# A change to a kernel

A Trainium2 kernel in Tile. Each change is traced through the code before it is run; then its result is given, and at the end why.

## The inputs

The reference program's inputs, by name, type and shape:

~~~text
x: float32 [64, 256, 320]
ctx_2048: float32 [64, 77, 512]
fside_S_0: float32 [256]
L0_xattn_Wq: float32 [320, 320]
L0_xattn_Wk: float32 [320, 512]
L0_xattn_Wv: float32 [320, 512]
L0_xattn_Wk_ip: float32 [320, 512]
L0_xattn_Wv_ip: float32 [320, 512]
L0_xattn_Wo: float32 [320, 320]
L0_xattn_bo: float32 [320]
L1_xattn_W_q: float32 [320, 320]
L1_xattn_W_k: float32 [512, 320]
L1_xattn_W_v: float32 [512, 320]
L1_xattn_W_k_ip: float32 [512, 320]
L1_xattn_W_v_ip: float32 [512, 320]
L1_xattn_W_out: float32 [320, 320]
L1_xattn_b_out: float32 [320]
~~~

## The kernel

This version passes the check below.

~~~python
from contextlib import ExitStack
import concourse.bass as bass
import concourse.tile as tile
from concourse import mybir
from concourse.masks import make_identity
from concourse._compat import with_exitstack
F32 = mybir.dt.float32
AF = mybir.ActivationFunctionType
ALU = mybir.AluOpType
AX = mybir.AxisListType
PSUM = bass.MemoryType.PSUM
H = 20
D = 16
C = 320
E = 512
S = 256
T = 77
NIP = 4
TT = T - NIP
P = 128
KE = E // P
PAD = 32
CP = H * PAD
HALF = 64
GV = T + D + 1
M = 64
GR = GV - M
R0, R1 = T - M, TT - M
QR = 32
SLOTS = H + 4
UNITS = (((0, 0), (0, 1), (1, 0), (1, 1), (2, 0)), ((2, 0), (0, 0), (0, 1), (1, 0), (1, 1)))
BU = len(UNITS[0])
PLACES = (16, 0, 24, 8, 32)
HT = H - 4
NU = 2 * BU
LAG = NU + 3
SCALE = D**-0.5
SEM = 0.5
EPS = 1e-12
def keep_order(tc, first):
    before = {}
    kept = {mybir.EngineType.PE, mybir.EngineType.Activation, mybir.EngineType.DVE, mybir.EngineType.Pool}
    for n, ins in enumerate(list(tc.nc.cur_bb.bb.instructions)):
        if ins.engine not in kept and not (ins.engine == mybir.EngineType.SP and n < first):
            continue
        if ins.engine in before:
            tc.add_manual_dep(
                ins, before[ins.engine].name,
                mybir.DependencyInfo(mybir.DependencyClass.NoSync, mybir.DependencyReason.DATA),
                reason="keep_order",
            )
        before[ins.engine] = ins
@with_exitstack
def tile_two_cross_attentions(ctx: ExitStack, tc: tile.TileContext, a: dict, out: bass.AP):
    nc = tc.nc
    x_in, c_in, cip_in = a["x"], a["ctx"], a["ctx_ip"]
    NB = x_in.shape[1] // S
    NP = NB // 2
    S2 = 2 * S
    const = ctx.enter_context(tc.tile_pool(name="const", bufs=1))
    big = ctx.enter_context(tc.tile_pool(name="big", bufs=2))
    sp = ctx.enter_context(tc.tile_pool(name="sp", bufs=2))
    small = ctx.enter_context(tc.tile_pool(name="small", bufs=4))
    psc = ctx.enter_context(tc.tile_pool(name="psc", bufs=1, space=PSUM))
    dram = ctx.enter_context(tc.tile_pool(name="dram", bufs=1, space=bass.MemoryType.DRAM))
    ptr = ctx.enter_context(tc.tile_pool(name="ptr", bufs=2, space=PSUM))
    pms = ctx.enter_context(tc.tile_pool(name="pms", bufs=2, space=PSUM))
    def load_chan(name, queue):
        w = const.tile([P, 4, C], F32, tag=name, name=name)
        nc.vector.memset(w[HALF:, 2, :], 0.0)
        nc.vector.memset(w[:HALF, 3, :], 0.0)
        queue.dma_start(w[:, :2, :], a[name][: 2 * P, :].rearrange("(i p) c -> p i c", p=P))
        for b in range(2):
            queue.dma_start(w[b * HALF : (b + 1) * HALF, 2 + b, :], a[name][2 * P :, :])
        return w
    def load_out(name, queue):
        w = const.tile([P, 4, C], F32, tag=name, name=name)
        nc.vector.memset(w[HALF:, 2, :], 0.0)
        nc.vector.memset(w[:HALF, 3, :], 0.0)
        rows = a[name].rearrange("(h d) c -> h d c", d=PAD)[:, :D, :]
        for i in range(2):
            queue.dma_start(w[:, i, :], rows[8 * i : 8 * i + 8])
        for b in range(2):
            queue.dma_start(w[b * HALF : (b + 1) * HALF, 2 + b, :], rows[HT:])
        return w
    def load_ctx_weight(name, queue, into=None):
        w = const.tile([P, KE, C], F32, tag=name, name=name) if into is None else into
        queue.dma_start(w, a[name].rearrange("(k p) c -> p k c", p=P))
        return w
    def load_bias(name, queue):
        w = const.tile([P, 3], F32, tag=name, name=name)
        queue.dma_start(w[:, :2], a[name][: 2 * P, :].rearrange("(i p) o -> p (i o)", p=P))
        for b in range(2):
            queue.dma_start(w[b * HALF : (b + 1) * HALF, 2:], a[name][2 * P :, :])
        return w
    cts, xts = {}, {}
    def load_context(p):
        ct = cts[p] = big.tile([P, KE, 2, T], F32, tag="ct", name=f"ct{p}", bufs=3)
        nc.sync.dma_start(
            ct.rearrange("p k b t -> p k (b t)"),
            c_in[:, 2 * p * T : 2 * (p + 1) * T].rearrange("(k p) t -> p k t", p=P),
        )
    def channels(tag, name, bufs):
        t = big.tile([P, 2 * S2 + S], F32, tag=tag, name=name, bufs=bufs)
        return t[:, : 2 * S2].rearrange("p (i t) -> p i t", i=2), t[:, 2 * S2 :]
    def load_x(p, queue=nc.sync):
        main, last = xts[p] = channels("x", f"x{p}", 4)
        t0 = p * S2
        queue.dma_start(main, x_in[: 2 * P, t0 : t0 + S2].rearrange("(i p) t -> p i t", p=P))
        for b in range(2):
            queue.dma_start(last[b * HALF : (b + 1) * HALF, :], x_in[2 * P :, t0 + b * S : t0 + (b + 1) * S])
    wv, wq, wo, bo = [None] * 2, [None] * 2, [None] * 2, [None] * 2
    cfs = {}
    def load_rows(i):
        r0 = i * P
        n = min(P, NB * T - r0)
        cf = cfs[i] = sp.tile([P, KE, P], F32, tag="cf", name=f"cf{i}")
        nc.sync.dma_start(cf[:, :, :n], c_in[:, r0 : r0 + n].rearrange("(k p) t -> p k t", p=P))
    def key_columns(l, c0, c1):
        return a[f"wk{l}"].rearrange("(k p) c -> p k c", p=P)[:, :, c0:c1]
    wk = [const.tile([P, KE, 2 * P], F32, tag=f"wk{l}", name=f"wk{l}") for l in range(2)]
    wk_last = const.tile([P, KE, P], F32, tag="wk_last", name="wk_last")
    nc.sync.dma_start(wk[0][:, :, :P], key_columns(0, 0, P))
    load_context(0)
    nc.sync.dma_start(wk[0][:, :, P:], key_columns(0, P, 2 * P))
    for l in range(2):
        nc.sync.dma_start(wk_last[:, :, l * HALF : (l + 1) * HALF], key_columns(l, 2 * P, C))
    wq[0] = load_chan("wq0", nc.scalar)
    load_x(0, nc.scalar)
    load_rows(0)
    wv[0], wv[1] = load_ctx_weight("wv0", nc.sync), load_ctx_weight("wv1", nc.sync)
    load_rows(1)
    nc.sync.dma_start(wk[1], key_columns(1, 0, 2 * P))
    wkip = big.tile([P, KE, C], F32, tag="x", name="wkip", bufs=4)
    wvip = big.tile([P, KE, C], F32, tag="x", name="wvip", bufs=4)
    cip = big.tile([P, 2 * S2 + S], F32, tag="aT1", name="cip", bufs=1)
    cip = cip[:, : KE * NIP * NB].rearrange("p (k t) -> p k t", k=KE)
    smask = const.tile([P, 2], F32, tag="smask", name="smask")
    def load_more(g):
        queue = nc.sync
        if g == 1:
            queue.dma_start(cip, cip_in.rearrange("(k p) t -> p k t", p=P))
            load_ctx_weight("wkip1", queue, wkip)
        elif g == 3:
            load_ctx_weight("wvip1", queue, wvip)
        elif g == 5:
            wo[0], bo[0] = load_out("wo0", queue), load_bias("bo0", queue)
        elif g == 6:
            wq[1] = load_chan("wq1", queue)
        elif g == 8:
            wo[1], bo[1] = load_out("wo1", queue), load_bias("bo1", queue)
            queue.dma_start(smask, a["smask"])
    ident = const.tile([P, P], F32, tag="ident", name="ident")
    make_identity(nc, ident)
    ones = const.tile([P, P], F32, tag="ones", name="ones")
    nc.vector.memset(ones, 1.0)
    def blocks(name, rows, n, width):
        m = const.tile([P, n], F32, tag=name, name=name)
        nc.gpsimd.memset(m, 1.0)
        nc.gpsimd.affine_select(
            out=m[:rows], in_=m[:rows], pattern=[[-width, n]], compare_op=ALU.is_ge,
            fill=0.0, base=0, channel_multiplier=1,
        )
        nc.gpsimd.affine_select(
            out=m[:rows], in_=m[:rows], pattern=[[width, n]], compare_op=ALU.is_ge,
            fill=0.0, base=width - 1, channel_multiplier=-1,
        )
        return m
    head_mask = blocks("head_mask", P, 8, D)
    for n in (4, 2):
        nc.gpsimd.tensor_add(head_mask[:, :n], head_mask[:, :n], head_mask[:, n : 2 * n])
    ip_mask = blocks("ip_mask", HT * NIP, HT, NIP)
    half = blocks("half", P, 2, M)
    rest0 = blocks("rest0", 8 * R0, 8, R0)
    rest1 = const.tile([P, 4, 2], F32, tag="rest1", name="rest1")
    nc.gpsimd.memset(rest1, 1.0)
    for sign in (1, -1):
        nc.gpsimd.affine_select(
            out=rest1, in_=rest1, pattern=[[-sign * QR, 4], [-sign * R1, 2]], compare_op=ALU.is_ge,
            fill=0.0, base=0 if sign > 0 else R1 - 1, channel_multiplier=sign,
        )
    for n in (2, 1):
        nc.gpsimd.tensor_add(rest1[:, :n], rest1[:, :n], rest1[:, n : 2 * n])
    rest1 = rest1[:, 0]
    gv = [const.tile([P, 3, 4, GV], F32, tag=f"gv{b}", name=f"gv{b}") for b in range(2)]
    gr = [const.tile([P, 3, 2, GR], F32, tag=f"gr{b}", name=f"gr{b}") for b in range(2)]
    for b in range(2):
        nc.vector.memset(gv[b][:, :, :, GV - 1 :], 1.0)
        nc.vector.memset(gr[b], 0.0)
        nc.gpsimd.tensor_copy(
            gr[b][:, :, :, GR - 1 :], rest1.unsqueeze(1).unsqueeze(3).broadcast_to([P, 3, 2, 1])
        )
    v_rest = [const.tile([P, C], F32, tag=f"v_rest{b}", name=f"v_rest{b}") for b in range(2)]
    g_rest = [const.tile([P, R0], F32, tag=f"g_rest{b}", name=f"g_rest{b}") for b in range(2)]
    for t in (*v_rest, *g_rest):
        nc.vector.memset(t, 0.0)
    parts1 = [const.tile([P, 5, 2, M], F32, tag=f"parts1{i}", name=f"parts1{i}") for i in range(3)]
    for t in parts1:
        nc.vector.memset(t[:, 4], 0.0)
    vip_rows = dram.tile([NIP * NB, C], F32, tag="vip_rows", name="vip_rows")
    v_rows = {}
    kipT = const.tile([P, 3, NIP * NB], F32, tag="kipT", name="kipT")
    rip = const.tile([P, NIP * NB], F32, tag="rip", name="rip")
    def image_keys(i):
        ps = pms.tile([P, 512], F32, tag="ms", name=f"kip_ps{i}")
        for k in range(KE):
            for r0, r1 in ((0, P),) if i < 2 else ((0, HALF), (HALF, P)):
                nc.tensor.matmul(
                    ps[r0:r1, : NIP * NB], wkip[:, k, i * P : min((i + 1) * P, C)], cip[:, k, :],
                    start=(k == 0), stop=(k == KE - 1),
                )
        nc.scalar.copy(kipT[:, i, :], ps[:, : NIP * NB])
    def image_rows():
        for r0 in range(0, NIP * NB, P):
            n = min(P, NIP * NB - r0)
            ps = pms.tile([P, 512], F32, tag="ms", name=f"vip_ps{r0}")
            for k in range(KE):
                nc.tensor.matmul(
                    ps[:n, :C], cip[:, k, r0 : r0 + n], wvip[:, k, :], start=(k == 0), stop=(k == KE - 1)
                )
            rows = small.tile([P, C], F32, tag="vm", name=f"vip_rows{r0}", bufs=1)
            nc.scalar.copy(rows[:n], ps[:n, :C])
            nc.sync.dma_start(vip_rows[r0 : r0 + n, :], rows[:n])
    def image_norms():
        sq = wkip.rearrange("p k c -> p (k c)")[:, : KE * NIP * NB].rearrange("p (k t) -> p k t", k=KE)
        nc.vector.tensor_mul(sq, cip, cip)
        ps = pms.tile([P, 512], F32, tag="ms", name="ss_ps")
        for k in range(KE):
            nc.tensor.matmul(ps[:, : NIP * NB], ones, sq[:, k, :], start=(k == 0), stop=(k == KE - 1))
        nc.vector.tensor_scalar_max(rip, ps[:, : NIP * NB], EPS * EPS)
        nc.scalar.activation(rip, rip, AF.Sqrt)
        nc.vector.reciprocal(rip, rip)
    kTs, kbds, qs, vips, aTs = {}, {}, {}, {}, {}
    def keys(l, p, i):
        nt = (T, TT)[l]
        if i == 0:
            kTs[l] = big.tile([P, 2, 2, T], F32, tag=f"kT{l}", name=f"kT{l}_{p}", bufs=1)
        ps = pms.tile([P, 512], F32, tag="ms", name=f"k_ps{l}_{p}_{i}")
        pv = ps[:, : 2 * nt].rearrange("p (b t) -> p b t", b=2)
        for k in range(KE):
            nc.tensor.matmul(
                pv, wk[l][:, k, i * P : (i + 1) * P], cts[p][:, k, :, :nt], start=(k == 0), stop=(k == KE - 1)
            )
        nc.scalar.copy(kTs[l][:, i, :, :nt], pv)
    def last_keys(p):
        ps = pms.tile([P, 512], F32, tag="ms", name=f"kl_ps{p}")
        pv = ps[:, : 2 * T].rearrange("p (b t) -> p b t", b=2)
        for k in range(KE):
            nc.tensor.matmul(pv, wk_last[:, k, :], cts[p][:, k], start=(k == 0), stop=(k == KE - 1))
        for l in range(2):
            nt = (T, TT)[l]
            kl = kls[l, p] = big.tile([P, 2, T], F32, tag=f"kl{l}", name=f"kl{l}_{p}", bufs=1 + l)
            own, other = (slice(h * HALF, (h + 1) * HALF) for h in (l, 1 - l))
            nc.scalar.copy(kl[own, :, :nt], pv[own, :, :nt])
            nc.sync.dma_start(kl[other, :, :nt], kl[own, :, :nt])
    kls = {}
    def place_image_keys(p):
        k = kipT[:, :, 2 * p * NIP : 2 * (p + 1) * NIP].rearrange("p i (b t) -> p i b t", b=2)
        nc.gpsimd.tensor_copy(kTs[1][:, :, :, TT:], k[:, :2])
        nc.gpsimd.tensor_copy(kls[1, p][:, :, TT:], k[:, 2])
    def keys_by_head(l, p, b):
        kbd = kbds[l, b] = big.tile([P, 3, 2, T], F32, tag=f"kbd{l}", name=f"kbd{l}_{p}_{b}")
        for i, k in ((slice(0, 2), kTs[l][:, :, b, :]), (slice(2, 3), kls[l, p][:, b : b + 1, :])):
            full = [P, k.shape[1], 2, T]
            nc.gpsimd.tensor_tensor(
                kbd[:, i], k.unsqueeze(2).broadcast_to(full),
                head_mask[:, :2].unsqueeze(1).unsqueeze(3).broadcast_to(full), ALU.mult,
            )
    stage = {}
    def value_rows(i, l):
        n = min(P, NB * T - i * P)
        if l == 0:
            stage[i] = sp.tile([P, 2, C], F32, tag="vs", name=f"vs{i}", bufs=1)
        ps = pms.tile([P, 512], F32, tag="ms", name=f"v_ps{l}_{i}")
        for k in range(KE):
            nc.tensor.matmul(ps[:n, :C], cfs[i][:, k, :n], wv[l][:, k, :], start=(k == 0), stop=(k == KE - 1))
        nc.scalar.copy(stage[i][:n, l, :], ps[:n, :C])
        if l:
            v_rows[i] = dram.tile([P, 2, C], F32, tag="v_rows", name=f"v_rows{i}", bufs=8)
            nc.sync.dma_start(v_rows[i][:n], stage[i][:n])
            if (i + 2) * P < NB * T:
                load_rows(i + 2)
    def from_rows(to, l, p, b, t0, t1):
        r0 = (2 * p + b) * T
        at, end = r0 + t0, r0 + t1
        while at < end:
            i, r = divmod(at, P)
            n = min(P - r, end - at)
            o = at - r0 - t0
            nc.sync.dma_start(to[o : o + n, :], v_rows[i][r : r + n, l, :])
            at += n
    v0s = {}
    fetched = {}
    def values(l, p, b):
        nt = (T, TT)[l]
        rem = nt - M
        vm = small.tile([P, C], F32, tag="vm", name=f"vm{l}_{p}_{b}", bufs=1)
        vr = v_rest[b] if l else small.tile([8 * rem, C], F32, tag="vr", name=f"vr{p}_{b}", bufs=1)
        for e in range(2):
            from_rows(vm[e * M : (e + 1) * M, :], l, p, b, 0, M)
        for i in range(8):
            r = i // 2 * QR + i % 2 * rem if l else i * rem
            from_rows(vr[r : r + rem, :], l, p, b, M, nt)
        fetched[l] = (vm, vr)
    def place_values(l, p, b):
        rem = (T, TT)[l] - M
        vm, vr = fetched[l]
        if l:
            for j in range(2):
                rows = slice(j * M, (j + 1) * M)
                for part in range(2):
                    nc.gpsimd.tensor_copy(
                        gv[b][rows, part, :, T : T + D].rearrange("p (e a) d -> p e a d", e=2),
                        vm[rows, 8 * D * part : 8 * D * (part + 1)].rearrange(
                            "p (a j e d) -> p j e a d", a=2, j=2, e=2
                        )[:, j],
                    )
                nc.gpsimd.tensor_copy(
                    gv[b][rows, 2, :, T : T + D].rearrange("p (e a) d -> p e a d", e=2),
                    vm[rows, HT * D + j * QR : HT * D + (j + 1) * QR]
                    .rearrange("p (e d) -> p e d", e=2).unsqueeze(2).broadcast_to([M, 2, 2, D]),
                )
            for r in range(4):
                rows = slice(r * QR, (r + 1) * QR)
                full = [QR, 2, 2, D]
                nc.gpsimd.tensor_tensor(
                    gr[b][rows, :2, :, T - M : T - M + D],
                    vr[rows, : HT * D].rearrange("p (i r e d) -> p r i e d", i=2, r=4, e=2)[:, r],
                    rest1[rows].unsqueeze(1).unsqueeze(3).broadcast_to(full), ALU.mult,
                )
                c0 = HT * D + r % 2 * QR
                nc.gpsimd.tensor_tensor(
                    gr[b][rows, 2, :, T - M : T - M + D], vr[rows, c0 : c0 + QR].rearrange("p (e d) -> p e d", e=2),
                    rest1[rows].unsqueeze(2).broadcast_to([QR, 2, D]), ALU.mult,
                )
            return
        v0, vr0 = v0s[b] = (
            small.tile([P, H // 2, 2, D], F32, tag="v0", name=f"v0_{p}_{b}", bufs=2),
            small.tile([8 * rem, SLOTS, D], F32, tag="vr0", name=f"vr0_{p}_{b}", bufs=2),
        )
        nc.gpsimd.tensor_tensor(
            v0, vm.rearrange("p (j e d) -> p j e d", e=2, d=D),
            half.unsqueeze(1).unsqueeze(3).broadcast_to([P, H // 2, 2, D]), ALU.mult,
        )
        n = 8 * rem
        v = vr[:n].rearrange("p (h d) -> p h d", d=D)
        nc.gpsimd.tensor_tensor(
            vr0[:, :16].rearrange("p (i g) d -> p i g d", g=8),
            v[:, :16].rearrange("p (i g) d -> p i g d", g=8),
            rest0[:n].unsqueeze(1).unsqueeze(3).broadcast_to([n, 2, 8, D]), ALU.mult,
        )
        nc.gpsimd.tensor_tensor(
            vr0[:, 16:].rearrange("p (i g) d -> p i g d", g=4),
            v[:, 16:].unsqueeze(1).broadcast_to([n, 2, 4, D]),
            rest0[:n].rearrange("p (i g) -> p i g", g=4).unsqueeze(3).broadcast_to([n, 2, 4, D]), ALU.mult,
        )
    def image_values(p, b):
        n, r0 = HT * NIP, (2 * p + b) * NIP
        vip = vips[p, b] = big.tile([n, 2 * P], F32, tag="vip", name=f"vip{p}_{b}", bufs=3)
        for h in range(HT):
            nc.sync.dma_start(vip[h * NIP : (h + 1) * NIP, :], vip_rows[r0 : r0 + NIP, : 2 * P])
    def place_image_values(p, b):
        n, vip = HT * NIP, vips[p, b]
        v = vip.rearrange("p (h d) -> p h d", d=D)
        nc.gpsimd.tensor_tensor(v, v, ip_mask[:n].unsqueeze(2).broadcast_to([n, HT, D]), ALU.mult)
    def last_image_values(p, b):
        r0 = (2 * p + b) * NIP
        v = vips[p, b, "last"] = small.tile([P, NIP, HALF], F32, tag="vlast", name=f"vlast{p}_{b}", bufs=1)
        nc.sync.dma_start(v, vip_rows[r0 : r0 + NIP, 2 * P :].unsqueeze(0).broadcast_to([P, NIP, HALF]))
    grams = {}
    def gram(p, b):
        ct = cts[p]
        ps = pms.tile([P, 512], F32, tag="ms", name=f"g_ps{p}_{b}")
        for k in range(KE):
            nc.tensor.matmul(ps[:TT, :T], ct[:, k, b, :TT], ct[:, k, b, :], start=(k == 0), stop=(k == KE - 1))
        r = rip[:TT, (2 * p + b) * NIP : (2 * p + b + 1) * NIP]
        g = small.tile([P, T], F32, tag="gram", name=f"gram{p}_{b}", bufs=2)
        rows = small.tile([TT, R0], F32, tag="gram_rest", name=f"gram_rest{p}_{b}", bufs=2)
        nc.scalar.copy(g[:M, :M], ps[:M, :M])
        nc.scalar.copy(rows, ps[:TT, M:T])
        nc.gpsimd.tensor_mul(rows[:, R1:], rows[:, R1:], r)
        nc.gpsimd.tensor_scalar_mul(g[:M, M:TT], rows[:M, :R1], 2.0)
        nc.gpsimd.tensor_copy(g[:M, TT:], rows[:M, R1:])
        nc.sync.dma_start(g[M:, :], g[:M, :])
        gx = g_rest[b]
        for i in range(8):
            r0 = i // 2 * QR + i % 2 * R1
            nc.sync.dma_start(gx[r0 : r0 + R1, :], rows[M:TT, :])
        grams[b] = g
    def place_gram(b):
        g, gx = grams[b], g_rest[b]
        nc.gpsimd.tensor_copy(
            gv[b][:, :, :, :T], g.unsqueeze(1).unsqueeze(1).broadcast_to([P, 3, 4, T])
        )
        full = [P, 3, 2, R0]
        nc.gpsimd.tensor_tensor(
            gr[b][:, :, :, :R0], gx.unsqueeze(1).unsqueeze(1).broadcast_to(full),
            rest1.unsqueeze(1).unsqueeze(3).broadcast_to(full), ALU.mult,
        )
    def halves(name, w, src):
        main, last = src
        ps = [pms.tile([P, 2, S], F32, tag="ms", name=f"{name}_{b}") for b in range(2)]
        for b in range(2):
            for k in range(2):
                for m in range(2):
                    nc.tensor.matmul(
                        ps[b][:, m, :], w[:, k, m * P : (m + 1) * P], main[:, k, b * S : (b + 1) * S],
                        start=(k == 0 and m == 0), stop=False,
                    )
        def rest():
            for m in range(2):
                for b in range(2):
                    rows = slice(b * HALF, (b + 1) * HALF)
                    nc.tensor.matmul(
                        ps[b][:, m, :], w[rows, 2 + b, m * P : (m + 1) * P], last[rows, :],
                        start=False, stop=(m == 1),
                    )
            return ps
        return rest
    held = {}
    def last_queries(l, p):
        main, last = xts[p]
        ps = pms.tile([P, 512], F32, tag="ms", name=f"q_ps{l}_{p}_2")
        to = [ps[s * HALF : (s + 1) * HALF, :S].rearrange("p (b t) -> p b t", b=2) for s in range(2)]
        for i in range(2):
            for s in range(2):
                nc.tensor.matmul(
                    to[s], wq[l][:, i, C - HALF :],
                    main[:, i, :].rearrange("p (b s t) -> p b s t", b=2, s=2)[:, :, s, :],
                    start=(i == 0), stop=False,
                )
        def rest():
            for b in range(2):
                for s in range(2):
                    nc.tensor.matmul(
                        to[s][:, b, :], wq[l][:, 2 + b, C - HALF :], last[:, s * P : (s + 1) * P],
                        start=False, stop=(b == 1),
                    )
            q = qs[l, p, 2] = big.tile([P, 2, P], F32, tag=f"q{l}2", name=f"q{l}_{p}_2", bufs=1)
            nc.scalar.copy(q.rearrange("p b t -> p (b t)"), ps[:, :S])
        return rest
    def queries(l, p):
        rest = halves(f"q_ps{l}_{p}", wq[l], xts[p])
        def end():
            ps = rest()
            q = big.tile([P, 2, S2], F32, tag=f"q{l}", name=f"q{l}_{p}", bufs=2 - l)
            for m in range(2):
                qs[l, p, m] = q[:, m, :]
            return [lambda b=b: nc.scalar.copy(q[:, :, b * S : (b + 1) * S], ps[b]) for b in range(2)]
        held["q"] = end
    def project(l, p):
        rest = halves(f"o_ps{l}_{p}", wo[l], aTs[l, p])
        def end():
            ps = rest()
            def out_of(m):
                to = xts[p][0][:, m, :]
                for b in range(2):
                    t = to[:, b * S : (b + 1) * S]
                    nc.vector.scalar_tensor_tensor(t, ps[b][:, m, :], bo[l][:, m : m + 1], t, ALU.add, ALU.add)
                if l:
                    nc.sync.dma_start(out[m * P : (m + 1) * P, p * S2 : (p + 1) * S2], to)
            return [lambda m=m: out_of(m) for m in range(2)]
        held["o"] = end
    def project_last(l, p):
        (main, last), to = aTs[l, p], xts[p][1]
        ps = pms.tile([P, 512], F32, tag="ms", name=f"o_ps{l}_{p}_2")[:, :S]
        c0, t0 = 2 * P, p * S2
        for k in range(3):
            for b in range(2):
                nc.tensor.matmul(
                    ps[b * HALF : (b + 1) * HALF, :], wo[l][:, k + b * (k == 2), c0:],
                    main[:, k, b * S : (b + 1) * S] if k < 2 else last, start=(k == 0), stop=(k == 2),
                )
        nc.vector.scalar_tensor_tensor(to, ps, bo[l][:, 2:], to, ALU.add, ALU.add)
        if l:
            for b in range(2):
                nc.sync.dma_start(out[c0:, t0 + b * S : t0 + (b + 1) * S], to[b * HALF : (b + 1) * HALF, :])
    stats = {}
    ws, pts = {}, {}
    def eight(t, u):
        return t[:, PLACES[u] : PLACES[u] + 8].rearrange("p (r e) ... -> p r e ...", e=2)
    SEM0 = 4 * T
    def scores(ps, start, stop, l, p, b, u):
        part, s = UNITS[l][u]
        q, kbd, t0 = qs[l, p, part], kbds[l, b], b * S + s * P
        for r in range(4):
            rows = slice(r * QR, (r + 1) * QR)
            nc.tensor.matmul(
                ps[:, r, 2 * T * l : 2 * T * (l + 1)], q[rows, b, :] if part == 2 else q[rows, t0 : t0 + P],
                kbd[rows, part].rearrange("p e t -> p (e t)"), start=start, stop=stop,
            )
    def shifted(ps, l, p, b, u):
        nt = (T, TT)[l]
        name = f"{l}_{p}_{b}{u}"
        if l and u == 0:
            stats[p, b] = (
                small.tile([P, 2 * H, NIP], F32, tag="att", name=f"att{p}_{b}", bufs=3),
                big.tile([P, 2 * H, NIP + D + 1], F32, tag="sums", name=f"sums{p}_{b}", bufs=3),
                small.tile([P, 2 * H], F32, tag="nrm", name=f"nrm{p}_{b}", bufs=3),
            )
        sc = ps[:, :, 2 * T * l : 2 * T * (l + 1)].rearrange("p r (e t) -> p r e t", t=T)
        mx = small.tile([P, 4, 2], F32, tag="mx", name=f"mx{name}")
        nc.vector.tensor_reduce(mx, sc[:, :, :, :nt], AX.X, ALU.max)
        w = ws[l] = sp.tile([P, 4, 2, T], F32, tag=f"w{l}", name=f"w{name}", bufs=2 - l)
        nc.vector.tensor_tensor(
            w, sc, mx.unsqueeze(3).broadcast_to([P, 4, 2, T]), ALU.subtract
        )
    def exponential(l, g, p, b, u):
        w = ws[l]
        if not l:
            nc.scalar.activation(w, w, AF.Exp, scale=SCALE)
            return
        two = ws[l] = parts1[g % 3]
        nc.scalar.activation(two[:, :4].rearrange("p (e a) j t -> p (a j) e t", e=2), w[:, :, :, :M], AF.Exp, scale=SCALE)
        nc.scalar.activation(
            rests(two), w[:, :, :, M:TT], AF.Exp, scale=SCALE
        )
        nc.gpsimd.tensor_copy(eight(stats[p, b][0], u), w[:, :, :, TT:])
    def rests(two):
        r = two[:, 4].rearrange("p j (a c) -> p (j a) c", c=QR)
        return r[:, :, : 2 * R1].rearrange("p r (e t) -> p r e t", e=2)
    def normalize(g):
        w = ws[0]
        sm = small.tile([P, 4, 2], F32, tag="sm", name=f"sm{g}")
        nc.vector.tensor_reduce(sm, w, AX.X, ALU.add)
        nc.vector.reciprocal(sm, sm)
        two = ws[0] = sp.tile([P, 8 * T], F32, tag="parts0", name=f"parts0_{g}")
        w, sm = (t.rearrange("p j g ... -> p (j g) ...") for t in (w, sm))
        for t0, t1 in ((0, M), (M, T)):
            nc.gpsimd.tensor_tensor(
                two[:, 8 * t0 : 8 * t1].rearrange("p (h t) -> p h t", h=8), w[:, :, t0:t1],
                sm.unsqueeze(2).broadcast_to([P, 8, t1 - t0]), ALU.mult,
            )
    def transposed(l, p, b, u, w):
        n = P if l else 8 * R0
        part, s = UNITS[l][u]
        flat = w.rearrange("p i j t -> p (i j t)") if l else w
        ps = ptr.tile([P, 4, P], F32, tag="tr", name=f"tr{l}_{p}_{b}{u}")
        pr = ptr.tile([P, 4, P], F32, tag="tr", name=f"rtr{l}_{p}_{b}{u}")
        for i in range(4):
            nc.tensor.transpose(ps[:, i, :], flat[:, i * P : (i + 1) * P], ident)
        nc.tensor.transpose(pr[:n, 0, :], flat[:, 4 * P : 4 * P + n], ident)
        if l:
            pts[1] = (
                sp.tile([P, 4, P], F32, tag="pt1", name=f"pt1_{p}_{b}_{u}"),
                sp.tile([n, P], F32, tag="pr1", name=f"pr1_{p}_{b}_{u}"),
            )
            nc.scalar.copy(pts[1][0], ps)
            nc.scalar.copy(pts[1][1], pr[:n, 0, :])
            return
        if part == 2:
            pt, rt = pts[0, 2, b] = (
                sp.tile([P, 2, S], F32, tag="pt2", name=f"pt2_{p}_{b}"),
                sp.tile([n, P], F32, tag="pr2", name=f"pr2_{p}_{b}"),
            )
            nc.scalar.copy(
                pt.rearrange("p l (s t) -> p s l t", s=2), ps.rearrange("p (s l) t -> p s l t", s=2)
            )
            nc.scalar.copy(rt, pr[:n, 0, :])
            return
        if s == 0:
            pts[0, part] = (
                sp.tile([P, 4, S], F32, tag="pt0", name=f"pt0_{p}_{b}_{part}"),
                sp.tile([n, S], F32, tag="pr0", name=f"pr0_{p}_{b}_{part}"),
            )
        pt, rt = pts[0, part]
        nc.scalar.copy(pt[:, :, s * P : (s + 1) * P], ps)
        nc.scalar.copy(rt[:, s * P : (s + 1) * P], pr[:n, 0, :])
    def keep_busy(n, pool=ptr, tag="tr"):
        if n:
            ps = pool.tile([P, 4, P], F32, tag=tag, name=f"busy{len(busy)}")
            busy.append(n)
            for i in range(n):
                nc.tensor.transpose(ps[:, i % 4, :], ident, ident)
    busy = []
    def semantics(ps, start, stop, p, b, u, rows):
        part, _ = UNITS[1][u]
        pt, rt = rows
        for i in range(4):
            for j in range(2):
                half_rows = slice(j * M, (j + 1) * M)
                at = SEM0 + i // 2 * GV
                nc.tensor.matmul(
                    ps[:, i % 2 * 2 + j, at : at + GV], pt[half_rows, i, :], gv[b][half_rows, part, i, :],
                    start=start and i < 2, stop=False,
                )
        for r in range(4):
            quarter = slice(r * QR, (r + 1) * QR)
            nc.tensor.matmul(
                ps[:, r, SEM0 : SEM0 + 2 * GV].rearrange("p (e d) -> p e d", d=GV)[:, :, M:],
                rt[quarter, :], gr[b][quarter, part], start=False, stop=stop,
            )
    def by_block(ps):
        return ps[:, :, SEM0 : SEM0 + 2 * GV].rearrange("p r (e t) -> p r e t", t=GV)
    def weighted(ps, p, b, u, w):
        sm = by_block(ps)
        prod = sp.tile([P, 4, 2, TT], F32, tag="prod", name=f"prod{p}_{b}{u}", bufs=1)
        nc.vector.tensor_tensor(
            prod[:, :, :, :M], sm[:, :, :, :M], w[:, :4].rearrange("p (e a) j t -> p (a j) e t", e=2), ALU.mult
        )
        nc.vector.tensor_tensor(prod[:, :, :, M:], sm[:, :, :, M:TT], rests(w), ALU.mult)
        return prod
    def attend(p, b, part):
        if (0, p) not in aTs:
            aTs[0, p] = channels("aT0", f"aT0_{p}", 1)
        main, last = aTs[0, p]
        pool, tag = (pms, "ms") if b or part else (ptr, "tr")
        ps = pool.tile([P, 2, S], F32, tag=tag, name=f"pv{p}_{b}_{part}")
        both = b == 1 and part == 1
        def heads(to, b, pair, pt, start):
            nc.tensor.matmul(
                to, v0s[b][0][:, pair].rearrange("p e d -> p (e d)"), pt, start=start, stop=False
            )
        def rest(to, b, slot, rt, stop):
            nc.tensor.matmul(
                to, v0s[b][1][:, slot : slot + 2].rearrange("p e d -> p (e d)"), rt, start=False, stop=stop
            )
        rows = [slice(j * PAD, (j + 1) * PAD) for j in range(4)]
        pt, rt = pts[0, part]
        for j in range(4):
            heads(ps[rows[j], 0, :], b, 4 * part + j, pt[:, j, :], True)
        for j in range(4):
            rest(ps[rows[j], 0, :], b, 2 * (4 * part + j), rt, not both)
        if both:
            for j in range(4):
                heads(ps[rows[j], 1, :], j // 2, 8 + j % 2, pts[0, 2, j // 2][0][:, j % 2, :], False)
            for s in range(2):
                for j in range(4):
                    rest(
                        ps[rows[j], 1, s * P : (s + 1) * P], j // 2, HT + 4 * s + 2 * (j % 2),
                        pts[0, 2, j // 2][1], s == 1,
                    )
        nc.scalar.copy(main[:, part, b * S : (b + 1) * S], ps[:, 0, :])
        if both:
            nc.scalar.copy(last, ps[:, 1, :])
    lasts = {}
    def text_output(p, b):
        sums = stats[p, b][1]
        rec = small.tile([P, 2 * H], F32, tag="rec", name=f"rec{p}_{b}", bufs=2)
        nc.vector.reciprocal(rec, sums[:, :, NIP + D])
        an = big.tile([P, 2, HT, D], F32, tag="an", name=f"an{p}_{b}", bufs=1)
        if b == 0:
            lasts[p] = big.tile([P, 2, 2, H - HT, D], F32, tag="an_last", name=f"an_last{p}", bufs=1)
        by_head(an, lasts[p][:, :, b], sums[:, :, NIP : NIP + D], rec)
        return an
    def text_transposed(p, b):
        an = made["an"]
        if b == 0:
            aTs[1, p] = channels("aT1", f"aT1_{p}", 1)
        main = aTs[1, p][0]
        for s in range(2):
            ps = ptr.tile([P, 4, P], F32, tag="tr", name=f"atr{p}_{b}{s}")
            t = an[:, s].rearrange("p h d -> p (h d)")
            for i in range(2):
                nc.tensor.transpose(ps[:, i, :], t[:, i * P : (i + 1) * P], ident)
            t0 = b * S + s * P
            nc.scalar.copy(main[:, :, t0 : t0 + P], ps[:, :2])
    def last_image_outputs(p, b):
        v = vips[p, b, "last"].rearrange("p t (h d) -> p t h d", d=D)
        w, to = weights[p, b, "last"], lasts[p][:, :, b]
        part = [P, 2, H - HT, D]
        for t in range(NIP):
            prod = small.tile(part, F32, tag="ip_last", name=f"ip_last{p}_{b}{t}", bufs=1)
            nc.gpsimd.tensor_tensor(
                prod, v[:, t].unsqueeze(1).broadcast_to(part), w[:, :, :, t].unsqueeze(3).broadcast_to(part), ALU.mult
            )
            nc.gpsimd.tensor_add(to, to, prod)
    def last_transposed(p):
        ps = pms.tile([P, 512], F32, tag="ms", name=f"ltr{p}")
        for s in range(2):
            nc.tensor.transpose(
                ps[:, s * P : (s + 1) * P], lasts[p][:, s].rearrange("p b h d -> p (b h d)"), ident
            )
        nc.scalar.copy(aTs[1, p][1], ps[:, :S])
    one = const.tile([P, 1], F32, tag="one", name="one")
    def by_head(to, last, t, factor):
        n = t.shape[2]
        for out, at in ((to[:, 0], 0), (last, HT), (to[:, 1], H + 4)):
            m = H - HT if out is last else HT
            full = [P, 2, m, n] if out is last else [P, m, n]
            k = 2 * m if out is last else m
            x, f = t[:, at : at + k], factor[:, at : at + k]
            if out is last:
                x = x.rearrange("p (s h) d -> p s h d", s=2)
                f = f.rearrange("p (s h) -> p s h", s=2)
            nc.gpsimd.tensor_tensor(out, x, f.unsqueeze(len(full) - 1).broadcast_to(full), ALU.mult)
    nums = {}
    full = [P, 2 * H, NIP]
    least = {}
    def image_least(p, b):
        total = stats[p, b][1][:, :, NIP + D]
        t = least[p, b] = small.tile([P, 2 * H], F32, tag="least", name=f"least{p}_{b}", bufs=1)
        nc.gpsimd.tensor_mul(t, total, total)
    def image_squares(p, b):
        r = stats[p, b][2]
        nc.vector.scalar_tensor_tensor(r, least[p, b], EPS * EPS, r, ALU.mult, ALU.max)
    def image_norm(p, b):
        r = stats[p, b][2]
        nc.scalar.activation(r, r, AF.Sqrt, scale=(SCALE / SEM) ** 2)
        nc.scalar.activation(one, r[:, :1], AF.Exp, scale=0.0)
    def image_scores(p, b):
        att, sums, r = stats[p, b]
        num = nums[p, b] = small.tile(full, F32, tag="num", name=f"num{p}_{b}", bufs=2)
        nc.vector.reciprocal(r, r)
        nc.gpsimd.tensor_mul(num, sums[:, :, :NIP], r.unsqueeze(2).broadcast_to(full))
        nc.gpsimd.tensor_add(num, num, att)
    def image_shifted(p, b):
        num = nums[p, b]
        most = small.tile([P, 2 * H], F32, tag="most", name=f"most{p}_{b}", bufs=1)
        nc.vector.tensor_reduce(most, num, AX.X, ALU.max)
        nc.gpsimd.tensor_sub(num, num, most.unsqueeze(2).broadcast_to(full))
    def image_exponential(p, b):
        nc.scalar.activation(nums[p, b], nums[p, b], AF.Exp, scale=SCALE)
    def image_weights(p, b):
        num = nums[p, b]
        m = small.tile([P, 2, H], F32, tag="imx", name=f"imx{p}_{b}", bufs=1)
        r = m.rearrange("p s h -> p (s h)")
        nc.vector.tensor_reduce(r, num, AX.X, ALU.add)
        nc.vector.reciprocal(r, r)
        nc.gpsimd.tensor_mul(m, m, smask.unsqueeze(2).broadcast_to([P, 2, H]))
        to = weights[p, b] = small.tile([P, 2, HT, NIP], F32, tag="iw", name=f"iw{p}_{b}", bufs=2)
        last = weights[p, b, "last"] = small.tile(
            [P, 2, H - HT, NIP], F32, tag="iw_last", name=f"iw_last{p}_{b}", bufs=1
        )
        by_head(to, last, num, r)
    weights = {}
    def image_transposed(p):
        n = HT * NIP
        ps = ptr.tile([P, 4, P], F32, tag="tr", name=f"itr{p}")
        for b in range(2):
            w = weights[p, b].rearrange("p s h t -> p s (h t)")
            for s in range(2):
                nc.tensor.transpose(ps[:n, 2 * b + s, :], w[:, s], ident)
        wT = big.tile([n, S2], F32, tag="iwT", name=f"iwT{p}", bufs=1)
        nc.scalar.copy(wT, ps[:n].rearrange("p j t -> p (j t)"))
        return wT
    def image_attend(p):
        wT = made["wT"]
        both = [pms.tile([P, 512], F32, tag="ms", name=f"ipv{p}_{i}") for i in range(2)]
        for b in range(2):
            for i in range(2):
                rows = slice(i * QR, (i + 1) * QR)
                nc.tensor.matmul(
                    both[i][:, b * S : (b + 1) * S], vips[p, b][rows, i * P : (i + 1) * P],
                    wT[rows, b * S : (b + 1) * S], start=True, stop=True,
                )
        def out_of(i):
            main = aTs[1, p][0]
            if p == NP - 1:
                nc.vector.tensor_add(main[:, i, :], both[i], main[:, i, :])
                return
            nc.scalar.copy(t[:, i, :], both[i])
            if i:
                nc.gpsimd.tensor_add(main, t, main)
        t = big.tile([P, 2, S2], F32, tag="ip_out", name=f"ip_out{p}", bufs=1)
        return [lambda i=i: out_of(i) for i in range(2)]
    made = {}
    def fillers(k, p):
        f = ([], [], [], [])
        def add(half, q, fn, *args):
            if 0 <= q < NP:
                f[half].append((fn, args))
        if k == 0:
            if p == 0:
                for l in range(2):
                    add(0, p, value_rows, 0, l)
                add(1, p, values, 0, p, 0)
            add(0, p - 1, gram, p - 1, 0)
            add(0, p - 3, project_last, 1, p - 3)
            add(2, p - 2, text_transposed, p - 2, 0)
            if p:
                add(2, p, place_values, 0, p, 0)
            add(2, p - 1, values, 1, p - 1, 0)
        elif k == 1:
            if p == 0:
                for l in range(2):
                    add(l, p, value_rows, 1, l)
                add(1, p, place_values, 0, p, 0)
            add(0, p - 1, project, 0, p - 1)
            add(1, p - 2, last_image_values, p - 2, 0)
            add(1, p - 1, place_gram, 0)
            add(1, p, keys_by_head, 0, p, 1)
            add(1, p - 1, keys_by_head, 1, p - 1, 0)
        elif k == 2:
            if p == 0:
                for i in range(2):
                    add(0, p, keys, 1, p, i)
            add(0, p - 1, project_last, 0, p - 1)
            add(1, p + 1, load_x, p + 1)
            add(1, p - 1, lambda: made.update(q=last_queries(1, p - 1)))
            add(2, p - 1, lambda: made["q"]())
            add(1, p - 1, place_values, 1, p - 1, 0)
            add(1, p, values, 0, p, 1)
        elif k == 3:
            add(0, p + 1, load_context, p + 1)
            add(0, p, lambda: last_queries(0, p)())
            if p == 0:
                add(1, p, image_keys, 0)
            add(1, p - 1, queries, 1, p - 1)
            add(1, p, place_values, 0, p, 1)
            add(1, p - 1, keys_by_head, 1, p - 1, 1)
        elif k == 4:
            if p == 0:
                add(0, p, image_keys, 1)
            else:
                add(0, p, keys, 1, p, 0)
            add(1, p - 1, values, 1, p - 1, 1)
            add(1, p - 2, last_image_outputs, p - 2, 0)
            add(1, p + 1, queries, 0, p + 1)
        elif k == 5:
            if p == 0:
                add(0, p, image_keys, 2)
            add(0, p + 1, keys, 0, p + 1, 0)
            add(1, p - 1, gram, p - 1, 1)
            add(2, p - 2, text_transposed, p - 2, 1)
            add(1, p - 2, last_image_values, p - 2, 1)
        elif k == 6:
            while len(made_rows) * P < min(NB, 2 * (p + 2)) * T:
                rows_todo.extend((len(made_rows), l) for l in range(2))
                made_rows.append(rows_todo[-1])
            for n in range(len(rows_todo) // 2):
                add(0, p, value_rows, *rows_todo.pop(0))
            if p == 0:
                add(0, p, image_norms)
            else:
                add(1, p, keys, 1, p, 1)
            add(1, p, place_image_keys, p)
        elif k == 7:
            add(0, p + 1, keys, 0, p + 1, 1)
            add(1, p + 1, last_keys, p + 1)
            add(1, p - 2, lambda: made.update(wT=image_transposed(p - 2)))
            add(1, p - 2, last_image_outputs, p - 2, 1)
            add(1, p - 1, image_values, p - 1, 0)
            if p == 0:
                add(1, p, image_rows)
        elif k == 8:
            while rows_todo:
                add(0, p, value_rows, *rows_todo.pop(0))
            add(1, p - 1, place_gram, 1)
            add(1, p + 1, keys_by_head, 0, p + 1, 0)
            add(1, p - 1, image_values, p - 1, 1)
            add(1, p - 1, place_values, 1, p - 1, 1)
            add(1, p - 2, last_transposed, p - 2)
            add(3, p - 2, lambda: held.update(i=lambda: image_attend(p - 2)))
        else:
            add(0, p - 2, project, 1, p - 2)
            add(1, p + 1, values, 0, p + 1, 0)
            for b in range(2):
                add(1, p - 1, place_image_values, p - 1, b)
        return f
    rows_todo, made_rows = [], [0, 1]
    def unit(g):
        return (g // NU, g % NU // BU, g % BU) if 0 <= g < NP * NU else None
    for i in range(2):
        keys(0, 0, i)
    last_keys(0)
    keys_by_head(0, 0, 0)
    queries(0, 0)
    for fn in held.pop("q")():
        fn()
    def sums_out(ps):
        nc.scalar.copy(eight(stats[before1[:2]][1], before1[2]), by_block(ps)[:, :, :, TT:])
        if ends:
            image_least(*before1[:2])
    last0 = last1 = before1 = None
    later, early, middle = {}, {}, {}
    for g in range(NP * NU + LAG + 12):
        p, k = divmod(g, NU)
        first, second, third, begin = fillers(k, p)
        if g == NU + 3:
            in_order = len(nc.cur_bb.bb.instructions)
        load_more(g)
        now = [unit(g), unit(g - LAG)]
        ps = prod = None
        for fn, args in early.pop(g, ()):
            fn(*args)
        drains = [fn for what in ("q", "o") if what in held for fn in held.pop(what)()]
        for fn in drains:
            fn()
        drains = []
        if now[0] or now[1] or before1:
            ps = psc.tile([P, 4, 512], F32, tag="sc", name=f"sc{g}")
            todo = []
            if before1:
                todo.append((semantics, (*before1[:3], before1[4])))
            for l in range(2):
                if now[l]:
                    todo.append((scores, (l, *now[l])))
            for n, (fn, args) in enumerate(todo):
                fn(ps, n == 0, n == len(todo) - 1, *args)
        for fn, args in begin:
            fn(*args)
        if "i" in held:
            drains += held.pop("i")()
        for fn in drains:
            fn()
        ends = before1 and before1[2] == BU - 1
        for l in range(2):
            if now[l]:
                shifted(ps, l, *now[l])
        if g in middle:
            fn, args = middle.pop(g)
            fn(*args)
        new1 = None
        if last1:
            transposed(1, *last1)
            new1 = (*last1, pts[1])
        if now[0] and k != 5:
            exponential(0, g, *now[0])
        if k == 2:
            for fn, args in first:
                fn(*args)
        if before1:
            prod = weighted(ps, *before1[:4])
        if g - NP * NU in (18, 19):
            keep_busy(6)
        if k != 2:
            for fn, args in first:
                fn(*args)
        if before1 and k in (1, 6, 8):
            sums_out(ps)
        if last0:
            transposed(0, *last0)
        idle = g - NP * NU
        if idle > 2:
            keep_busy(14 if now[1] else {13: 12, 14: 16, 15: 14, 16: 16, 17: 16}.get(idle, 0))
        if idle == 17:
            fn, args = second.pop(0)
            fn(*args)
            keep_busy(8)
        if now[0] and k == 5:
            exponential(0, g, *now[0])
        if before1 and k not in (1, 6, 8):
            sums_out(ps)
        if now[1]:
            exponential(1, g, *now[1])
        if now[0]:
            normalize(g)
        for fn, args in later.pop(g, ()):
            fn(*args)
        if before1:
            q, b, u = before1[:3]
            nc.vector.tensor_reduce(eight(stats[q, b][2], u), prod, AX.X, ALU.add)
            if ends:
                image_squares(q, b)
                made["an"] = text_output(q, b)
                later[g + 1] = [(image_scores, (q, b))]
                middle[g + 2] = (image_shifted, (q, b))
                later[g + 2] = [(image_exponential, (q, b))]
                early[g + 3] = [(image_weights, (q, b))]
        for fn, args in second:
            fn(*args)
        if last0:
            q, b, u, _ = last0
            if u == 1 or u == BU - 1:
                attend(q, b, int(u > 1))
        for fn, args in third:
            fn(*args)
        if g in (6, 7, 9, 10, 18, 19) or -6 <= idle <= -2:
            keep_busy(8, pms, "ms")
        if ends:
            image_norm(*before1[:2])
        last0 = (*now[0], ws[0]) if now[0] else None
        before1 = new1
        last1 = (*now[1], ws[1]) if now[1] else None
    keep_order(tc, in_order)
def kernel(**inputs):
    import numpy as np
    import concourse.bacc as bacc
    from concourse.bass_utils import run_bass_kernel_spmd
    given = {k: np.asarray(v) for k, v in inputs.items()}
    nb = given["x"].shape[0]
    ctx_rows = given["ctx_2048"].reshape(nb * T, E)
    ip_rows = given["ctx_2048"][:, TT:, :].reshape(nb * NIP, E)
    def padded(w):
        rows = np.zeros((H, PAD, C), w.dtype)
        rows[:, :D] = w.reshape(H, D, C)
        return rows.reshape(CP, C)
    laid = {
        "x": given["x"].reshape(nb * S, C).T,
        "ctx": ctx_rows.T,
        "ctx_ip": ip_rows.T,
        "smask": given["fside_S_0"].reshape(S // P, P).T,
        "wq0": given["L0_xattn_Wq"].T,
        "wk0": given["L0_xattn_Wk"].T,
        "wv0": given["L0_xattn_Wv"].T,
        "wo0": padded(given["L0_xattn_Wo"].T),
        "bo0": given["L0_xattn_bo"].reshape(C, 1),
        "wq1": given["L1_xattn_W_q"],
        "wk1": given["L1_xattn_W_k"],
        "wv1": given["L1_xattn_W_v"],
        "wkip1": given["L1_xattn_W_k_ip"],
        "wvip1": given["L1_xattn_W_v_ip"],
        "wo1": padded(given["L1_xattn_W_out"]),
        "bo1": given["L1_xattn_b_out"].reshape(C, 1),
    }
    nc = bacc.Bacc("TRN2", target_bir_lowering=False, num_devices=1)
    arrays, aps = {}, {}
    for name, v in laid.items():
        v = np.ascontiguousarray(v)
        arrays[f"in_{name}_dram"] = v
        aps[name] = nc.dram_tensor(
            f"in_{name}_dram", v.shape, mybir.dt.from_np(v.dtype), kind="ExternalInput"
        ).ap()
    out = nc.dram_tensor("out_0_dram", (C, nb * S), F32, kind="ExternalOutput").ap()
    with tile.TileContext(nc) as tc:
        tile_two_cross_attentions(tc, aps, out)
    r = run_bass_kernel_spmd(nc, [arrays], core_ids=[0])
    got = r.results[0]["out_0_dram"]
    return np.ascontiguousarray(got.T).reshape(nb, S, C)
~~~

## The check

Each version is built for the chip and then run in the instruction-level simulator with its race detector on. The run must end, and the outputs must be finite and agree with the reference within bounds. A version can fail by a data race, a semaphore race, a deadlock, NaN or inf, wrong values, a read of memory that it has not written, or a refusal by the build. The simulator fills memory that was never written with NaN and refuses most reads of bytes that still belong to an earlier tile. Tile gives a tile its slot at its first write; tiles of one tag take their slots in the order in which the code first writes them, while other ready work may be reordered; a deadlock over slots is found when the kernel is built. The race detector takes semaphore waits and drains, with what follows from them, as order. Queue order serves between TensorE's matmuls and transposes, except in the row-tile case below; on another engine it does not order a compute instruction's write after an earlier compute instruction's read, whatever the distance. It also counts as data races, when nothing orders them, two engines on one PSUM bank and 32-partition quadrant, reads included; two matmuls from different row tiles of one tiling mode into one bank and quadrant; and two Pool instructions in which different Q7 cores both read or both write the same 16 partitions, the cores being counted from each operand's start partition. A wait on an engine's compute instruction covers its earlier compute instructions. Most reads of SBUF or PSUM bytes last written under another tensor's name are refused, padding included.

## Change 1, to the kernel above

~~~diff
--- before.py
+++ after.py
@@ -666,7 +666,8 @@
             )
             nc.gpsimd.tensor_add(to, to, prod)
     def last_transposed(p):
-        ps = pms.tile([P, 512], F32, tag="ms", name=f"ltr{p}")
+        pool, tag = (ptr, "tr") if p == NP - 1 else (pms, "ms")
+        ps = pool.tile([P, 512], F32, tag=tag, name=f"ltr{p}")
         for s in range(2):
             nc.tensor.transpose(
                 ps[:, s * P : (s + 1) * P], lasts[p][:, s].rearrange("p b h d -> p (b h d)"), ident
@@ -799,13 +800,16 @@
             add(1, p - 1, queries, 1, p - 1)
             add(1, p, place_values, 0, p, 1)
             add(1, p - 1, keys_by_head, 1, p - 1, 1)
+            if p - 2 == NP - 1:
+                add(1, p - 2, last_image_outputs, p - 2, 0)
         elif k == 4:
             if p == 0:
                 add(0, p, image_keys, 1)
             else:
                 add(0, p, keys, 1, p, 0)
             add(1, p - 1, values, 1, p - 1, 1)
-            add(1, p - 2, last_image_outputs, p - 2, 0)
+            if p - 2 < NP - 1:
+                add(1, p - 2, last_image_outputs, p - 2, 0)
             add(1, p + 1, queries, 0, p + 1)
         elif k == 5:
             if p == 0:
@@ -840,10 +844,13 @@
             add(1, p + 1, keys_by_head, 0, p + 1, 0)
             add(1, p - 1, image_values, p - 1, 1)
             add(1, p - 1, place_values, 1, p - 1, 1)
-            add(1, p - 2, last_transposed, p - 2)
+            if p - 2 < NP - 1:
+                add(1, p - 2, last_transposed, p - 2)
             add(3, p - 2, lambda: held.update(i=lambda: image_attend(p - 2)))
         else:
             add(0, p - 2, project, 1, p - 2)
+            if p - 2 == NP - 1:
+                add(1, p - 2, last_transposed, p - 2)
             add(1, p + 1, values, 0, p + 1, 0)
             for b in range(2):
                 add(1, p - 1, place_image_values, p - 1, b)
@@ -912,8 +919,6 @@
                 fn(*args)
         if before1:
             prod = weighted(ps, *before1[:4])
-        if g - NP * NU in (18, 19):
-            keep_busy(6)
         if k != 2:
             for fn, args in first:
                 fn(*args)
~~~

### Trace

1. The hunks in order.
 - `last_transposed`: the PSUM tile `ltr{p}` comes from `ptr`/"tr" when `p == NP - 1`, else from `pms`/"ms". The shape stays [P, 512] F32.
 - Fillers k == 3: `last_image_outputs(p - 2, 0)` is added to `second` when p - 2 == NP - 1.
 - Fillers k == 4: the same call is now limited to p - 2 < NP - 1.
 - Fillers k == 8: `last_transposed(p - 2)` is limited to p - 2 < NP - 1.
 - Fillers k == 9: `last_transposed(p - 2)` is added to `second` when p - 2 == NP - 1.
 - Main loop: `keep_busy(6)` at idle 18 and 19 (tag "tr") is removed.

2. Calendar of the tail. NU = 10 and LAG = 13, so the loop runs to idle = 13 + 12 - 1 = 24. With p = NP + 1, idle is 10 to 19, so k = 3, 4, 8, 9 are idle 13, 14, 18, 19. `add` needs 0 <= q < NP. With q = NP - 1 the new entries are accepted, and each call still occurs exactly once per p: for p - 2 = 0 up to NP - 2 at k = 4 and k = 8, for NP - 1 at k = 3 and k = 9. Negative q passes the `<` test but is dropped by `add`. No call is lost or doubled.

3. Does `last_image_outputs(NP-1, 0)` at idle 13 find its inputs? It reads `vips[p, 0, "last"]`, `weights[p, 0, "last"]` and `lasts[p][:, :, 0]`.
 - Unit (NP-1, 0, 4) of layer 1 is `now[1]` where g - 13 = NP*NU - 6, so idle 7. It is `last1` at idle 8 and `before1` at idle 9, where `ends` holds.
 - At idle 9 `text_output` writes `lasts[p][:, :, 0]` through `by_head`. Then `later[g + 1]` is idle 10, `middle[g + 2]` and `later[g + 2]` are idle 11, and `early[g + 3]` puts `image_weights` at idle 12.
 - `last_image_values(NP-1, 0)` is at k == 1, idle 11.
 All three precede idle 13 in the code, so the dictionary entries exist and the bytes have writers under those names. The margin over the weights is one trip; `early[g + 3] = [(image_weights, (q, b))]` closes it.

4. Could the earlier call upset the one-slot tags "vlast", "iw_last", "ip_last"? For "vlast", tile (NP-1, 0) takes the slot after the reads of (NP-2, 1), which are at k == 7, idle 7. Its own reads now end at idle 13, and (NP-1, 1) is written at idle 15. For "iw_last", the next writer is `image_weights(NP-1, 1)`: unit (NP-1, 1, 4) ends at idle 14, so that is idle 17. "ip_last" is written and read only within this function, and its next use is idle 17. Every lifetime ends no later than before, so no slot cycle arises.

5. Neighbours on Pool. At idle 12 come the `by_head` multiplies and the `att` copy from `exponential(1, ...)`; at idle 14 come `image_least`, `text_output(NP-1, 1)`. The moved instructions are [P, ...] operands starting at partition 0, as are these neighbours, so core k keeps partitions 16k to 16k+15 on both sides and no two different cores meet on one group. `text_output(NP-1, 1)` writes `lasts[p][:, :, 1]`, not the `b` = 0 elements that the moved adds write. The dependencies that remain are tracked by tile access and get their waits. Can Pool now wait for something behind it? The vlast DMA needs only `vip_rows` and the slot freed at idle 7; weights need DVE and ACT work of idle 12. Neither depends on Pool work after idle 13.

6. Does `last_transposed(NP-1)` at idle 19 come before its readers? It runs in `second`. `project(1, NP-1)` runs in `first` of the same trip, and `halves` reads there only `main` and `w`. The reader of `last` is `rest()`, held in `held["o"]` and run by the `drains` at idle 20. `project_last(1, NP-1)` reads `last` at k == 0, idle 20. Both follow `nc.scalar.copy(aTs[1, p][1], ps[:, :S])` in the code, so the read has a writer and a tracked dependency. `aTs[1, p]` was made by `text_transposed(p, 0)` at idle 12, so `project` can unpack it. `lasts[p]` is final: `last_image_outputs(NP-1, 1)` is at k == 7, idle 17.

7. Would the transposes sit between the two parts of an open accumulation? `halves` opens two "ms" tiles at idle 19, and both slots stay held until the DVE work of idle 20. An "ms" tile for `ltr` there would need a slot freed only by later PE work, and `keep_order` fixes PE in code order: a deadlock. The diff sends this case to `ptr`, so the "ms" question falls away. In the new bank, transposes clear only that bank's written-bits; the open groups lie in the two other banks. Two live tiles never share a bank.

8. Is a "tr" slot free at idle 19? "tr" users late: idle 17 gives `keep_busy(16)`, `itr`, `keep_busy(8)`. For idle 18 and 19, `now[1]` is None and the dict `.get` gives 0, so none. `ltr` takes the slot of `itr`, whose last reader is `nc.scalar.copy(wT, ...)`, done before `image_attend` at idle 18 could read `wT`. The other slot holds a busy tile with no reader, ended by PE itself. The slot is obtainable without any later instruction. The bank has no other engine in it: the next reader is the ACT copy, which depends on both transposes.

9. Row tiles. `itr` transposes and `ltr` transposes both contract over all 128 partitions, so no different row tiles meet in that bank. In "ms", `image_attend` uses 32-row tiles into its two banks at idle 18; formerly `ltr` followed, now `halves` of idle 19 takes those slots directly. Each was read by DVE `nc.vector.tensor_add(main[:, i, :], both[i], ...)`, and the reuse must wait on those reads, which themselves followed the matmuls. PE-to-PE order is therefore carried by a wait, not only by the queue.

10. Shapes and bytes. `ps` [P, 512] F32 is 2 KiB, equal to [P, 4, P]; PSUM stays 4 + 2 + 2 = 8 banks. The transposes write columns 0 to 255 and the copy reads `:S` = 256 columns, so no unwritten bytes are read. Matmul output in PSUM and ACT reading it are legal.

11. The removed `keep_busy(6)`: its tiles had no reader, so no data goes with it. Waits on its slots served only itself. `busy{len(busy)}` names remain unique. `second.pop(0)` at idle 17 concerns k == 7, whose list is unaltered: `image_transposed` is still first.

12. Weighing. No fault was found. The riskiest new access is the late write of `aTs[1, NP-1]`'s `last` part at idle 19, after `project` has begun; it is closed because `last` is first read in `rest()`, called from `held["o"]` at idle 20. The bank side is closed by `(ptr, "tr") if p == NP - 1`. The forecast is that this version passes; the leftover risk lies in scheduling not visible in the printed lines.

Verdict before the run: it passes the check (chance of passing: 92 in 100).

### Result

The version passed the check. It also gave the right result on a Trainium2 chip.

## Why change 1 passed

A near version deadlocked:

~~~text
DeadlockException: Deadlock detected!
Tile ltr31_38932 (needed by I-38933, InstMatmult from kernel.py::671) is waiting for a slot of tag 'ms' of pool 'pms' (bufs=2); all of that tag's slots are held by o_ps1_31_0_38922, o_ps1_31_1_38923.
If the tiles on a line above must be live at the same time, raise bufs= for their tag or give some of them another tag.
  line 1010, in kernel: with tile.TileContext(nc) as tc:
~~~

From that version to this one:

~~~diff
--- before.py
+++ after.py
@@ -667,5 +667,6 @@
             nc.gpsimd.tensor_add(to, to, prod)
     def last_transposed(p):
-        ps = pms.tile([P, 512], F32, tag="ms", name=f"ltr{p}")
+        pool, tag = (ptr, "tr") if p == NP - 1 else (pms, "ms")
+        ps = pool.tile([P, 512], F32, tag=tag, name=f"ltr{p}")
         for s in range(2):
             nc.tensor.transpose(
~~~

The easiest place to break is trip NP*NU + 19. There `first` runs `project(1, NP - 1)`, whose `halves` opens two "ms" tiles, and `second` then runs `last_transposed(NP - 1)`. "ms" has `bufs=2`. The two tiles are freed only after the next trip pops `held["o"]`: `rest()` finishes the sums and `out_of` reads them.

`rest()` reads `last`, which `last_transposed` writes through `nc.scalar.copy(aTs[1, p][1], ps[:, :S])`. So an "ms" tile for `ltr` would wait for slots whose release needs `ltr` itself.

The near version keeps `pms.tile(... tag="ms" ...)` and differs only there. Its message says `ltr31` waits for a slot of tag 'ms', all held by `o_ps1_31_0` and `o_ps1_31_1`; the cycle through `last` comes from the code.

The rule, from code and message: a tile cannot take a slot whose release depends on that tile. `(ptr, "tr") if p == NP - 1` breaks the cycle. With `keep_busy(6)` gone, the "tr" slots were last used by `itr`, which the ACT copy to `wT` empties, and by a `keep_busy` tile without a reader; neither release needs `ltr`. For smaller p the call stays at k == 8, outside that span. The passing version ran correctly on a chip; the near one gave no program.

The trace in hindsight. Step 7 decided it: it predicted that an "ms" tile at idle 19 would deadlock against the two tiles of `halves`, which is the near version's message. Step 8 closed the "tr" side.

Step 6 has one false item: "was made by `text_transposed(p, 0)` at idle 12". The call is `add(2, p - 2, text_transposed, p - 2, 0)` under k == 0, so idle 10. Its conclusion stands, since idle 10 precedes idle 19.

Step 5 also places ACT work for the weights at idle 12: `image_exponential` is in `later[g + 2]`, so idle 11, and only the DVE and Pool work of `image_weights` is at idle 12. Its conclusion stands, since both precede idle 13.

The other trips recount correctly: `ends` at idle 9 and 14, `image_weights` at 12 and 17, `last_image_values` at 11 and 15.

The pass settles the doubts about the moved Pool work, the slot of `itr` and the scheduling left open in step 12 for this check; the chip run gave the right result too.

To carry over. When a call that needs a PSUM tile is moved behind code that opens accumulations in the same tag, count that tag's slots, and check whether closing those accumulations reads what the moved call writes.
